# A change to a kernel

A Trainium2 kernel in raw Bass. Each change is traced through the code before it is run; then its result is given, and at the end why.

## The inputs

From the reference program:

~~~python
kernel_name = 'mk_adj_ffn_d1_adj_r2_4bbfc5'
~~~

The reference program's inputs, by name, type and shape:

~~~text
x: float32 [10000, 128]
adj: float32 [10000, 10000]
L0_gnn_item_feat: float32 [10000, 128]
L0_gnn_W_item: float32 [128, 128]
L0_gnn_b_item: float32 [128]
L0_gnn_W_user: float32 [128, 128]
L0_gnn_b_user: float32 [128]
L0_ffn_gate_w: float32 [128, 8]
L0_ffn_gate_b: float32 [8]
L0_ffn_w1: float32 [8, 128, 512]
L0_ffn_b1: float32 [8, 512]
L0_ffn_w2: float32 [8, 512, 128]
L0_ffn_b2: float32 [8, 128]
~~~

## The kernel

This version passes the check below. Parts that the changes do not touch are left out, as marked.

~~~python
from contextlib import ExitStack
import concourse.bass as bass
from concourse import mybir
ALU = mybir.AluOpType
ACT = mybir.ActivationFunctionType
AX = mybir.AxisListType
F32 = mybir.dt.float32
F32R = mybir.dt.float32r
U32 = mybir.dt.uint32
HID = 128
USERS = 10000
ITEMS = 10000
TILES = 4
TP = 125
BLOCK = TILES * TP
BLOCKS = USERS // BLOCK
FULL = ITEMS // 128
REM = ITEMS - FULL * 128
CHUNKS = FULL + 1
SIZES = [4] * 19 + [3]
GROUPS = len(SIZES)
FIRST = [sum(SIZES[:g]) for g in range(GROUPS)]
GMAX = max(SIZES)
RAW = 5
HI_RING = 4
LO_RING = 4
PER_RAW = GROUPS // RAW
PEEL = 4
COUNTED = BLOCKS - 3
assert sum(SIZES) == CHUNKS and GMAX <= 4 and BLOCKS * BLOCK == USERS
EXPERTS = 8
FF = 512
FC = FF // 128
CAP = -(-5 * USERS // (4 * EXPERTS))
SLOT_P = 98
UNIT = 4 * SLOT_P
UNITS_E = -(-CAP // UNIT)
SLOTS_E = UNITS_E * UNIT
SLOTS = EXPERTS * SLOTS_E
UNITS = EXPERTS * UNITS_E
RUN = 14
RUNS = SLOTS_E // RUN
EDGE = EXPERTS * RUN
assert SLOTS_E % RUN == 0 and max(RUNS, EDGE) <= TP
BODY = 2 * UNITS_E
LAG_IN, LAG_MID, LAG_Y, LAG_OUT = 1, 2, 3, 5
REC = 132
C_GATE, C_RSTD, C_NB, C_TOK = 128, 129, 130, 131
NO_TOKEN = 16384
BEYOND = 1.0e6
EPS = 1e-5
CLIP = 1.0e4
W2 = FC * HID + FC + 1
COLS = {}
_at = 0
for _name, _n in (("ident", 128), ("tri", TP), ("rev", TILES * EXPERTS), ("tok", 2 * TILES),
                  ("w_user", HID), ("gate_w", EXPERTS), ("gate_b", TILES * EXPERTS),
                  ("run_at", 1), ("run_no", EXPERTS), ("edge_of", EXPERTS),
                  ("starts", RUNS), ("edge_no", 1), ("edge_at", 1), ("b_user", 1)):
    COLS[_name] = (_at, _at + _n)
    _at += _n
NCONST = _at
def build(nc, adj_m, adj_r, items_t, x, consts, item_consts, w1, w2, rec_d, out):
    ctx = ExitStack()
    with ctx:
        def sb(name, shape, dt=F32):
            return ctx.enter_context(nc.sbuf_tensor(name, shape, dt))
        def sem(name):
            return ctx.enter_context(nc.semaphore(name))
        cst = sb("cst", [128, NCONST])
        def const(name, rows=128):
            a, b = COLS[name]
            return cst[0:rows, a:b]
        ident = const("ident")
        h_hi = sb("h_hi", [128, CHUNKS * HID], F32R)
        h_lo = sb("h_lo", [128, CHUNKS * HID], F32R)
        raw = sb("raw", [128, RAW, GMAX * BLOCK])
        a_hi = sb("a_hi", [128, HI_RING, GMAX * BLOCK], F32R)
        a_lo = sb("a_lo", [128, LO_RING, GMAX * BLOCK], F32R)
        early = sb("early", [128, max(3 * GMAX * HID, 2 * FF + 2 * W2)])
        items = early[:, 0:2 * GMAX * HID].rearrange("p (r n) -> p r n", r=2)
        zeros = early[:, 0:RUN * REC]
        h_raw = early[:, 2 * GMAX * HID:3 * GMAX * HID]
        xb = sb("xb", [TP, 2, TILES, HID])
        rows = sb("rows", [TP, TILES, HID])
        colsT = sb("colsT", [128, BLOCK])
        gnn = sb("gnn", [128, BLOCK])
        w_item, b_item = gnn[:, 0:HID], gnn[:, HID:2 * HID]
        rec = sb("rec", [TP, 2, TILES, REC])
        ones = sb("ones", [TP, TP])
        counts = sb("counts", [TP, EXPERTS])
        neghalf = sb("neghalf", [TP, TILES])
        st = sb("st", [TP, TILES, 6])
        mv = sb("mv", [TP, TILES, 2])
        ve = sb("ve", [TP, TILES])
        xst = sb("xst", [TP, TILES, 6])
        xmv = sb("xmv", [TP, TILES, 2])
        xve = sb("xve", [TP, TILES])
        xrs = sb("xrs", [TP, TILES])
        xnb = sb("xnb", [TP, TILES])
        carrier_dve = sb("carrier_dve", [1, 1])
        carrier_pool = sb("carrier_pool", [TP, 3])
        lg = sb("lg", [TP, TILES, EXPERTS])
        lgm = sb("lgm", [TP, TILES, EXPERTS])
        mx = sb("mx", [TP, TILES])
        ex = sb("ex", [TP, TILES, EXPERTS])
        exs = sb("exs", [TP, TILES])
        wmask = sb("wmask", [TP, TILES, EXPERTS])
        best = sb("best", [TP, TILES])
        oh = sb("oh", [TP, TILES, EXPERTS])
        run = sb("run", [TP, TILES, EXPERTS])
        place = sb("place", [TP, TILES, EXPERTS])
        placed = sb("placed", [TP, TILES, EXPERTS])
        pos1 = sb("pos1", [TP, TILES])
        drop = sb("drop", [TP, TILES])
        slotf = sb("slotf", [TP, TILES])
        slot = sb("slot", [TP, 2, TILES], U32)
        tok = sb("tok", [TP, 2, TILES])
        kept_out = sb("kept_out", [TP, 2, TILES], U32)
        over = sb("over", [TP, TILES])
        cut = sb("cut", [TP, EXPERTS])
        used = sb("used", [RUNS, EXPERTS])
        clear_runs = sb("clear_runs", [RUNS, EXPERTS], U32)
        cut_of = sb("cut_of", [EDGE, EXPERTS])
        begun = early[0:EDGE, RUN * REC:RUN * REC + RUNS]
        edge, runs_begun, edge_no, edge_slot, taken = (sb(name, [EDGE, 1]) for name in
                                                       ("edge", "runs_begun", "edge_no", "edge_slot", "taken"))
        clear_edge = sb("clear_edge", [EDGE, 1], U32)
        base = sb("base", [TP, TILES])
        wb1 = early[:, 0:2 * FF].rearrange("p (r n) -> p r n", r=2)
        wb2 = early[:, 2 * FF:2 * FF + 2 * W2].rearrange("p (r n) -> p r n", r=2)
        tail_at = [0]
        rawf = raw[:, :, :].rearrange("p r n -> p (r n)")
        def tail(rows, ring, *shape):
            n = 1
            for s in shape:
                n *= s
            a = tail_at[0]
            tail_at[0] += ring * n
            assert tail_at[0] <= RAW * GMAX * BLOCK
            v = rawf[0:rows, a:a + ring * n]
            if len(shape) == 1:
                return v.rearrange("p (r a) -> p r a", r=ring)
            return v.rearrange("p (r a b) -> p r a b", r=ring, a=shape[0])
        hm = tail(128, 2, FC, UNIT)
        recq = tail(SLOT_P, BODY, 4, REC)
        x2q = tail(SLOT_P, 2, 4, HID)
        x2q_hi, x2q_lo = (t[:, 0, 0:2 * UNIT].rearrange("p (r n) -> p r n", r=2) for t in (a_hi, a_lo))
        w1_hi, w1_lo = (t[:, 1, 0:2 * FF].rearrange("p (r n) -> p r n", r=2) for t in (a_hi, a_lo))
        yT = [t[:, 0:UNIT] for t in (gnn, colsT)]
        y = tail(SLOT_P, 1, 4, HID)
        ypos = xb[0:SLOT_P, 0, :, :].rearrange("p j d -> p (j d)").unsqueeze(1)
        yneg = xb[0:SLOT_P, 1, :, :].rearrange("p j d -> p (j d)").unsqueeze(1)
        ymask = rows[0:SLOT_P, :, :].rearrange("p j d -> p (j d)").unsqueeze(1)
        yout = tail(SLOT_P, 2, 4, HID)
        toki = sb("toki", [SLOT_P, BODY, 4], U32)
        bank = [ctx.enter_context(nc.psum_tensor(f"bank{i}", [128, 512], F32)) for i in range(8)]
        acc = bank[0:2]
        ps_gnn, ps_x, ps_g, ps_h0, ps_h1 = bank[2:7]
        ps_logit = ps_g[0:TP, 0:TILES * EXPERTS].rearrange("p (j e) -> p j e", j=TILES)
        ps_count = bank[7][0:TP, 0:EXPERTS]
        ps_total = bank[7][0:TP, EXPERTS:2 * EXPERTS]
        ps_h = [ps_h0, ps_h1]
        ps_mid, ps_in, ps_y, ps_out = bank[0:4], bank[4], bank[5], bank[6]
        consts_loaded = sem("consts_loaded")
        zeros_set = sem("zeros_set")
        total_done = sem("total_done")
        clear_runs_ready = sem("clear_runs_ready")
        clear_edge_ready = sem("clear_edge_ready")
        runs_cleared = sem("runs_cleared")
        edges_cleared = sem("edges_cleared")
        scattered = [sem(f"scattered{i}") for i in range(2)]
        passed_on = [sem(f"passed_on{i}") for i in range(2)]
        set_up = sem("set_up")
        items_loaded = [sem(f"items_loaded{i}") for i in range(2)]
        h_product = sem("h_product")
        h_biased = sem("h_biased")
        h_hi_ready = sem("h_hi_ready")
        h_lo_ready = sem("h_lo_ready")
        raw_loaded = [sem(f"raw_loaded{i}") for i in range(RAW)]
        hi_ready = sem("hi_ready")
        lo_ready = sem("lo_ready")
        hi_used = sem("hi_used")
        lo_used = sem("lo_used")
        x_loaded = [sem(f"x_loaded{i}") for i in range(2)]
        x_var = sem("x_var")
        x_rstd = sem("x_rstd")
        x_norm = sem("x_norm")
        xl_ready = sem("xl_ready")
        xl_turned = sem("xl_turned")
        xlT_ready = sem("xlT_ready")
        users_done = sem("users_done")
        gnn_ready = sem("gnn_ready")
        gnn_turned = sem("gnn_turned")
        x1_ready = sem("x1_ready")
        var_ready = sem("var_ready")
        rstd_ready = sem("rstd_ready")
        norm_ready = sem("norm_ready")
        x2_ready = sem("x2_ready")
        x2_turned = sem("x2_turned")
        x2T_ready = sem("x2T_ready")
        logits_done = sem("logits_done")
        shifted = sem("shifted")
        exp_done = sem("exp_done")
        run_ready = sem("run_ready")
        count_done = sem("count_done")
        slots_ready = sem("slots_ready")
        dve_chain = sem("dve_chain")
        dve_unused_chain = sem("dve_unused_chain")
        x_chain_done = sem("x_chain_done")
        x1_chain_done = sem("x1_chain_done")
        weights_loaded = [sem(f"weights_loaded{i}") for i in range(2)]
        recq_loaded = [sem(f"recq_loaded{i}") for i in range(BODY)]
        x2q_ready = sem("x2q_ready")
        x2q_turned = sem("x2q_turned")
        x2q_hi_ready = sem("x2q_hi_ready")
        x2q_lo_ready = sem("x2q_lo_ready")
        w1_hi_ready = sem("w1_hi_ready")
        w1_lo_ready = sem("w1_lo_ready")
        mid_done = sem("mid_done")
        hm_ready = sem("hm_ready")
        y_done = sem("y_done")
        yT_ready = sem("yT_ready")
        y_turned = sem("y_turned")
        yout_ready = sem("yout_ready")
        y_gated = sem("y_gated")
        y_parts = sem("y_parts")
# ... lines 228 to 230 left out
            def __init__(self, eng, s, per):
                self.eng, self.s, self.per, self.n, self.base = eng, s, per, 0, 0
            def round(self, r):
                assert self.n in (0, self.per), (self.n, self.per)
                self.n, self.base = 0, r * self.per
            def did(self, ins):
                ins.then_inc(self.s, 1)
                self.n += 1
            def link(self, ins):
                self.did(ins)
                self.eng.wait_ge(self.s, self.base + self.n)
        def blocks(eng, body):
            for i in range(PEEL // 2):
                for q in range(2):
                    body(i, q)
            with eng.Fori(PEEL // 2, BLOCKS // 2 - 1) as i:
                for q in range(2):
                    body(i, q)
            for q in range(2):
                body(BLOCKS // 2 - 1, q)
        def steps(eng, step):
            for k in range(BODY):
                step(0, k, k)
            with eng.Fori(1, UNITS // BODY) as i:
                for k in range(BODY):
                    step(i, k, None)
            for s in range(UNITS, UNITS + LAG_OUT):
                step(s // BODY, s % BODY, s)
        def has(at, lag):
            return at is None or 0 <= at - lag < UNITS
        def group_cols(g):
            return SIZES[g] * BLOCK
        def loads(b, g):
            extra = 1 if g % RAW == (GROUPS - 1) % RAW else 0
            return (b * (PER_RAW + extra) + g // RAW + 1 + (1 if g == GROUPS - 1 else 0)) * 16
        def wait_on_dve(dve, s, n):
            dve.wait_ge(s, n)
            nc.vector.memset(carrier_dve[:, :], 0.0)
        def wait_on_pool(pool, s, n, cell=0):
            pool.wait_ge(s, n)
            return nc.gpsimd.tensor_tensor(carrier_pool[:, cell:cell + 1], ones[:, 0:1], ones[:, 0:1], ALU.add)
        block = ctx.enter_context(nc.Block())
        @block.sync
        def _(sp):
            x_rows = x.rearrange("(r j) d -> r (j d)", j=TILES)
            parts = ((0, 112), (112, TP))
            def load_items(g):
                if g >= 2:
                    sp.wait_ge(h_product, g - 1)
                a = FIRST[g] * 128
                b = min(a + SIZES[g] * 128, ITEMS)
                sp.dma_start(items[:, g % 2, 0:b - a], items_t[:, a:b]).then_inc(items_loaded[g % 2], 16)
            def load_x(i, q):
                b = i * 2 + q
                for lo, hi in parts:
                    sp.dma_start(xb[lo:hi, q, :, :].rearrange("p j d -> p (j d)"),
                                 x_rows[bass.ds(b * TP + lo, hi - lo), :]).then_inc(x_loaded[q], 16)
            def body(i, q):
                b = i * 2 + q
                fixed = isinstance(b, int)
                for g in range(GROUPS):
                    if not fixed or b > 0 or g >= RAW:
                        sp.wait_ge(lo_ready, b * GROUPS + g - RAW + 1)
                    last = g == GROUPS - 1
                    n = (SIZES[g] - last) * BLOCK
                    a = FIRST[g] * BLOCK
                    adj_b = adj_m[b] if fixed else adj_m[bass.ds(b, 1), :, :].rearrange("o p n -> (o p) n")
                    sp.dma_start(raw[:, g % RAW, 0:n], adj_b[:, a:a + n],
                                 max_dma_last_dim=16384).then_inc(raw_loaded[g % RAW], 16)
                    if last:
                        rem_b = adj_r[b] if fixed else adj_r[bass.ds(b, 1), :, :].rearrange("o p n -> (o p) n")
                        sp.dma_start(raw[0:REM, g % RAW, n:n + BLOCK], rem_b).then_inc(raw_loaded[g % RAW], 16)
                    if fixed and b == 0 and g + 2 < GROUPS:
                        load_items(g + 2)
                    if fixed and b == 0 and g == 6:
                        load_x(0, 1)
                    if not fixed or 0 < b < BLOCKS - 1:
                        if g == 14:
                            sp.wait_ge(x1_ready, b)
                            load_x(i + q, 1 - q)
# ... lines 311 to 316 left out
            def load_weights(e, slot_, wait):
                if wait:
                    sp.wait_ge(yT_ready, (e - 1) * UNITS_E)
                w1_e = w1[bass.ds(e, 1), :, :].rearrange("o p n -> (o p) n")
                w2_e = w2[bass.ds(e, 1), :, :].rearrange("o p n -> (o p) n")
                sp.dma_start(wb1[:, slot_, :], w1_e).then_inc(weights_loaded[slot_], 16)
                sp.dma_start(wb2[:, slot_, :], w2_e).then_inc(weights_loaded[slot_], 16)
            rec_units = rec_d.rearrange("(r j) c -> r (j c)", j=4)
            def load_rec(q, k, wait):
                if wait:
                    sp.wait_ge(toki_ready, q - BODY + 1)
                    sp.wait_ge(yout_ready, q - BODY + 1)
                sp.dma_start(recq[:, k, :, :].rearrange("p j c -> p (j c)"),
                             rec_units[bass.ds(q * SLOT_P, SLOT_P), :]).then_inc(recq_loaded[k], 16)
# ... lines 331 to 349 left out
        def _(act):
            act.wait_ge(consts_loaded, 32)
            def h_high(g):
                act.wait_ge(h_biased, g + 1)
                a, n = FIRST[g] * HID, SIZES[g] * HID
                m = n - HID if g == GROUPS - 1 else n
                last = nc.scalar.copy(h_hi[:, a:a + m], h_raw[:, 0:m])
                if m < n:
                    last = nc.scalar.copy(h_hi[0:REM, a + m:a + n], h_raw[0:REM, m:n])
                last.then_inc(h_hi_ready, 1)
            def high(b, g):
                act.wait_ge(raw_loaded[g % RAW], loads(b, g))
                if not isinstance(b, int) or b > 0 or g >= HI_RING:
                    act.wait_ge(hi_used, b * GROUPS + g - HI_RING + 1)
                    act.wait_ge(lo_ready, b * GROUPS + g - HI_RING + 1)
                m = group_cols(g)
                nc.scalar.copy(a_hi[:, g % HI_RING, 0:m], raw[:, g % RAW, 0:m]).then_inc(hi_ready, 1)
            def take_gnn(n, q):
                act.wait_ge(lo_used, (n + 1) * GROUPS)
                if not isinstance(n, int) or n > 0:
                    act.wait_ge(gnn_turned, n)
                nc.scalar.activation(gnn[:, 0:BLOCK], acc[q][:, 0:BLOCK], ACT.Identity,
                                     bias=const("b_user")).then_inc(gnn_ready, 1)
            def normalize_x(b, q):
                act.wait_ge(x_norm, b + 1)
                if not isinstance(b, int) or b > 1:
                    act.wait_ge(x2_turned, b - 1)
                for j in range(TILES):
                    last = nc.scalar.activation(rows[:, j, :], xb[:, q, j, :], ACT.Identity,
                                                scale=xrs[:, j:j + 1], bias=xnb[:, j:j + 1])
                last.then_inc(xl_ready, 1)
            def take_xl(b):
                act.wait_ge(xl_turned, b + 1)
                if not isinstance(b, int) or b > 1:
                    act.wait_ge(logits_done, b - 1)
                nc.scalar.copy(colsT[:, :], ps_x[:, 0:BLOCK]).then_inc(xlT_ready, 1)
            def normalize_x1(n, q):
                act.wait_ge(norm_ready, n + 1)
                if not isinstance(n, int) or n < BLOCKS - 1:
                    act.wait_ge(xl_turned, n + 2)
                for j in range(TILES):
                    last = nc.scalar.activation(rows[:, j, :], rec[:, q, j, 0:HID], ACT.Identity,
                                                scale=rec[:, q, j, C_RSTD:C_RSTD + 1],
                                                bias=rec[:, q, j, C_NB:C_NB + 1])
                last.then_inc(x2_ready, 1)
            def take_x2(n):
                act.wait_ge(x2_turned, n + 1)
                if not isinstance(n, int) or n < BLOCKS - 1:
                    act.wait_ge(users_done, n + 2)
                nc.scalar.copy(colsT[:, :], ps_x[:, 0:BLOCK]).then_inc(x2T_ready, 1)
            def exps(m):
                act.wait_ge(shifted, m + 1)
                nc.scalar.activation(ex[:, :, :], lgm[:, :, :], ACT.Exp).then_inc(exp_done, 1)
            def body(i, q):
                b = i * 2 + q
                fixed = isinstance(b, int)
                for g in range(GROUPS):
                    high(b, g)
                    if fixed and b == 0 and g + 1 < GROUPS:
                        h_high(g + 1)
                    if g == 4 and (not fixed or b > 0):
                        take_gnn(b - 1, 1 - q)
                    if g == 6:
                        normalize_x(b, q)
                    if g == 7 and (not fixed or b > 1):
                        exps(b - 2)
                    if g == 12:
                        take_xl(b)
                    if g == 13 and (not fixed or b > 0):
                        normalize_x1(b - 1, 1 - q)
                    if g == 18 and (not fixed or b > 0):
                        take_x2(b - 1)
# ... lines 422 to 428 left out
            def bias_of(k, lag, col):
                return wb2[:, (k - lag) // UNITS_E % 2, FC * HID + col:FC * HID + col + 1]
# ... lines 431 to 467 left out
        def _(dve):
# ... lines 469 to 475 left out
            def each(t):
                return t[:, :].unsqueeze(2).broadcast_to([TP, TILES, EXPERTS])
            def h_bias(g):
# ... lines 479 to 481 left out
                n = SIZES[g]
                m = n - 1 if g == GROUPS - 1 else n
                last = v.tensor_tensor(h_raw[:, 0:m * HID].rearrange("p (c d) -> p c d", d=HID),
                                       ps_h[g % 2][:, 0:m * HID].rearrange("p (c d) -> p c d", d=HID),
# ... lines 486 to 490 left out
            def h_low(g):
                dve.wait_ge(h_hi_ready, g + 1)
                a, n = FIRST[g] * HID, SIZES[g] * HID
                m = n - HID if g == GROUPS - 1 else n
                last = v.tensor_tensor(h_lo[:, a:a + m], h_raw[:, 0:m], h_hi[:, a:a + m].bitcast(F32), ALU.subtract)
                if m < n:
                    last = v.tensor_tensor(h_lo[0:REM, a + m:a + n], h_raw[0:REM, m:n],
                                           h_hi[0:REM, a + m:a + n].bitcast(F32), ALU.subtract)
                last.then_inc(h_lo_ready, 1)
            def low(b, g):
                dve.wait_ge(hi_ready, b * GROUPS + g + 1)
                if not isinstance(b, int) or b > 0 or g >= LO_RING:
                    dve.wait_ge(lo_used, b * GROUPS + g - LO_RING + 1)
                m = group_cols(g)
                v.tensor_tensor(a_lo[:, g % LO_RING, 0:m], raw[:, g % RAW, 0:m],
                                a_hi[:, g % HI_RING, 0:m].bitcast(F32), ALU.subtract).then_inc(lo_ready, 1)
            def variance(rows_of, stats, means, out_var, own_chain, done):
                for j in range(TILES):
                    last = v.bn_stats(stats[:, j, :], rows_of[:, j, 0:HID])
                own_chain.did(last)
                wait_on_dve(dve, own_chain.s, own_chain.base + own_chain.n)
                for j in range(TILES):
                    last = v.bn_aggr(means[:, j, :], stats[:, j, :])
                own_chain.link(last)
                v.tensor_scalar(out_var[:, :].unsqueeze(2), means[:, :, 1:2], EPS, None,
                                ALU.add).then_inc(done, 1)
            def x_variance(i, q):
                b = i * 2 + q
                x_chain.round(b)
                dve.wait_ge(x_loaded[q], (i + 1) * 32)
                variance(xb[:, q, :, :], xst, xmv, xve, x_chain, x_var)
            def x_offset(b):
                dve.wait_ge(x_rstd, b + 1)
                if not isinstance(b, int) or b > 0:
                    dve.wait_ge(xl_ready, b)
                v.scalar_tensor_tensor(out=xnb[:, :].unsqueeze(2), in0=xmv[:, :, 0:1], scalar=-1.0,
                                       in1=xrs[:, :].unsqueeze(2), op0=ALU.mult,
                                       op1=ALU.mult).then_inc(x_norm, 1)
            def add_x(n, q, pairs):
                x1_chain.round(n)
                dve.wait_ge(gnn_turned, n + 1)
                if not isinstance(n, int) or n > 1:
                    dve.wait_ge(scattered[q], pairs * (TILES * 16))
                    dve.wait_ge(passed_on[q], pairs * (TILES * 16))
                v.scalar_tensor_tensor(out=rec[:, q, :, 0:HID],
                                       in0=ps_gnn[0:TP, :].rearrange("p (j d) -> p j d", j=TILES), scalar=0.0,
                                       in1=xb[:, q, :, :], op0=ALU.max, op1=ALU.add).then_inc(x1_ready, 1)
                dve.wait_ge(x1_ready, n + 1)
                variance(rec[:, q, :, :], st, mv, ve, x1_chain, var_ready)
            def x1_offset(n, q):
                dve.wait_ge(rstd_ready, n + 1)
                v.scalar_tensor_tensor(out=rec[:, q, :, C_NB:C_NB + 1], in0=mv[:, :, 0:1], scalar=-1.0,
                                       in1=rec[:, q, :, C_RSTD:C_RSTD + 1], op0=ALU.mult,
                                       op1=ALU.mult).then_inc(norm_ready, 1)
            def choose(n):
# ... lines 546 to 558 left out
                chain.link(v.tensor_tensor(run[:, 2, :], run[:, 1, :], oh[:, 2, :], ALU.add))
                v.tensor_tensor(run[:, 3, :], run[:, 2, :], oh[:, 3, :], ALU.add).then_inc(run_ready, 1)
            def find_unused():
                dve.wait_ge(total_done, 1)
                unused_chain.round(0)
                unused_chain.link(v.tensor_scalar(cut[:, :], ps_total, float(CAP), None, ALU.min))
                unused_chain.did(v.tensor_scalar(used[:, :], cut[0:RUNS, :], const("run_at", RUNS), BEYOND,
                                                 ALU.is_gt, ALU.mult))
                unused_chain.link(v.tensor_tensor(cut_of[:, :], cut[0:EDGE, :], const("edge_of", EDGE), ALU.mult))
                unused_chain.link(v.tensor_reduce(edge[:, :], cut_of[:, :], AX.X, ALU.add))
                v.tensor_tensor(clear_runs[:, :], used[:, :], const("run_no", RUNS),
                                ALU.add).then_inc(clear_runs_ready, 1)
            def find_edges():
                unused_chain.link(v.tensor_scalar(begun[:, :], const("starts", EDGE), edge[:, :], None, ALU.is_lt))
                unused_chain.link(v.tensor_reduce(runs_begun[:, :], begun[:, :], AX.X, ALU.add))
                unused_chain.did(v.tensor_scalar(edge_no[:, :], runs_begun[:, :], float(RUN), const("edge_no", EDGE),
                                                 ALU.mult, ALU.add))
                unused_chain.link(v.tensor_scalar(edge_slot[:, :], runs_begun[:, :], float(RUN),
                                                  const("edge_at", EDGE), ALU.mult, ALU.add))
                unused_chain.link(v.tensor_tensor(taken[:, :], edge[:, :], edge_no[:, :], ALU.is_gt))
                v.scalar_tensor_tensor(out=clear_edge[:, :], in0=taken[:, :], scalar=BEYOND,
                                       in1=edge_slot[:, :], op0=ALU.mult, op1=ALU.add).then_inc(clear_edge_ready, 1)
            def assign(n, q):
                dve.wait_ge(count_done, n + 1)
                dve.wait_ge(run_ready, n + 1)
                chain.link(v.tensor_tensor(place[:, :, :], run[:, :, :],
                                           ps_count.unsqueeze(1).broadcast_to([TP, TILES, EXPERTS]), ALU.add))
# ... lines 586 to 602 left out
            def body(i, q):
                b = i * 2 + q
                fixed = isinstance(b, int)
                for g in range(GROUPS):
                    low(b, g)
                    if fixed and b == 0 and g + 1 < GROUPS:
                        h_low(g + 1)
                    if fixed and b == 0 and g + 2 < GROUPS:
                        h_bias(g + 2)
                    if g == 1:
                        x_offset(b)
                    if g == 2 and (not fixed or b > 1):
                        choose(b - 2)
                    if g == 7 and (not fixed or b > 1):
                        assign(b - 2, q)
                    if g == 8 and (not fixed or b > 0):
                        add_x(b - 1, 1 - q, i + q - 1)
                    if g == 9 and fixed and b == BLOCKS - 1:
                        find_unused()
                    if g == 10 and (not fixed or b > 0):
                        x1_offset(b - 1, 1 - q)
                    if g == 11 and fixed and b == BLOCKS - 1:
                        find_edges()
                    if g == 19 and (not fixed or b < BLOCKS - 1):
                        x_variance(i + q, 1 - q)
# ... lines 628 to 642 left out
            x1_offset(BLOCKS - 1, 1)
            choose(BLOCKS - 1)
            assign(BLOCKS - 1, 1)
            def step(i, k, at):
                s = i * BODY + k
                if has(at, 0) and k % UNITS_E == 0:
                    e = k // UNITS_E
                    dve.wait_ge(w1_hi_ready, i * 2 + e + 1)
                    v.tensor_tensor(w1_lo[:, e, :], wb1[:, e, :], w1_hi[:, e, :].bitcast(F32),
                                    ALU.subtract).then_inc(w1_lo_ready, 1)
                if has(at, LAG_IN):
                    u = (k - LAG_IN) % 2
                    dve.wait_ge(x2q_hi_ready, s)
                    v.tensor_tensor(x2q_lo[:, u, :], ps_in[:, 0:UNIT], x2q_hi[:, u, :].bitcast(F32),
                                    ALU.subtract).then_inc(x2q_lo_ready, 1)
                if has(at, LAG_OUT):
                    u, r = (k - LAG_OUT) % 2, (k - LAG_OUT) % BODY
                    n = s - LAG_OUT
                    dve.wait_ge(y_turned, n + 1)
                    yf = y[:, 0, :, :].rearrange("p j d -> p (j d)")
                    if at is None or at > LAG_OUT:
                        dve.wait_ge(yout_ready, n)
                    v.tensor_tensor(y[:, 0, :, :], ps_out[0:SLOT_P, :].rearrange("p (j d) -> p j d", j=4),
                                    recq[:, r, :, C_GATE:C_GATE + 1].broadcast_to([SLOT_P, 4, HID]),
                                    ALU.mult).then_inc(y_gated, 1)
                    dve.wait_ge(y_gated, n + 1)
                    v.tensor_scalar(ypos[:, 0, :], yf, 0.0, CLIP, ALU.max, ALU.min)
                    v.tensor_scalar(yneg[:, 0, :], yf, 0.0, -CLIP, ALU.min, ALU.max)
                    v.tensor_scalar(ymask[:, 0, :].bitcast(U32), yf, 0.0, 0.0, ALU.mult,
                                    ALU.not_equal).then_inc(y_parts, 1)
                    dve.wait_ge(y_parts, n * 3 + 1)
                    v.tensor_tensor(ypos[:, 0, :], ypos[:, 0, :], yneg[:, 0, :], ALU.add).then_inc(y_parts, 1)
                    wait_on_dve(dve, y_parts, n * 3 + 2)
                    v.copy_predicated(yf, ymask[:, 0, :].bitcast(U32), ypos[:, 0, :]).then_inc(y_parts, 1)
                    dve.wait_ge(y_parts, n * 3 + 3)
                    if at is None or at - LAG_OUT >= 2:
                        dve.wait_ge(sent[u], (i * (BODY // 2) + (k - LAG_OUT) // 2) * 64)
                    v.tensor_tensor(yout[:, u, :, :], y[:, 0, :, :], recq[:, r, :, 0:HID],
                                    ALU.add).then_inc(yout_ready, 1)
            steps(dve, step)
        @block.gpsimd
        def _(pool):
            p = nc.gpsimd
            def x_scale(b):
                pool.wait_ge(x_var, b + 1)
                if not isinstance(b, int) or b > 0:
                    pool.wait_ge(xl_ready, b)
                p.tensor_tensor(xrs[:, :], xve[:, :], neghalf[:, :], ALU.pow).then_inc(x_rstd, 1)
            def x1_scale(n, q):
                pool.wait_ge(var_ready, n + 1)
                p.tensor_tensor(rec[:, q, :, C_RSTD:C_RSTD + 1], ve[:, :].unsqueeze(2),
                                neghalf[:, :].unsqueeze(2), ALU.pow).then_inc(rstd_ready, 1)
            def scatter(m, q):
                wait_on_pool(pool, slots_ready, m + 1, q)
                for j in range(TILES):
                    p.indirect_dma_start(rec_d, bass.IndirectOffsetOnAxis(ap=slot[:, q, j:j + 1], axis=0),
                                         rec[:, q, j, :], None, bounds_check=SLOTS - 1,
                                         oob_is_err=False).then_inc(scattered[q], 16)
                for j in range(TILES):
                    p.indirect_dma_start(out, bass.IndirectOffsetOnAxis(ap=kept_out[:, q, j:j + 1], axis=0),
                                         rec[:, q, j, 0:HID], None, bounds_check=USERS - 1,
                                         oob_is_err=False).then_inc(passed_on[q], 16)
            def set_zeros():
                pool.wait_ge(h_lo_ready, GROUPS)
                p.memset(zeros[0:TP, :], 0.0).then_inc(zeros_set, 1)
                pool.wait_ge(zeros_set, 1)
            def clear_edges():
                pool.wait_ge(clear_edge_ready, 1)
                p.indirect_dma_start(rec_d, bass.IndirectOffsetOnAxis(ap=clear_edge[:, :], axis=0),
                                     zeros[0:EDGE, 0:REC], None, bounds_check=SLOTS - 1,
                                     oob_is_err=False).then_inc(edges_cleared, 16)
            def clear_slots():
                pool.wait_ge(clear_runs_ready, 1)
                for e in range(EXPERTS):
                    p.indirect_dma_start(rec_d.rearrange("(n r) c -> n (r c)", r=RUN),
                                         bass.IndirectOffsetOnAxis(ap=clear_runs[:, e:e + 1], axis=0),
                                         zeros[0:RUNS, :], None, bounds_check=SLOTS // RUN - 1,
                                         oob_is_err=False).then_inc(runs_cleared, 16)
            def body(i, q):
                b = i * 2 + q
                fixed = isinstance(b, int)
                if not fixed or b > 1:
                    scatter(b - 2, q)
                if not fixed or b > 0:
                    x1_scale(b - 1, 1 - q)
                if fixed and b == BLOCKS - 1:
                    clear_edges()
                    clear_slots()
                if not fixed or b < BLOCKS - 1:
                    x_scale(b + 1)
            pool.wait_ge(set_up, 4)
            x_scale(0)
            body(0, 0)
            set_zeros()
            body(0, 1)
            for i in range(1, PEEL // 2):
                for q in range(2):
                    body(i, q)
            with pool.Fori(PEEL // 2, BLOCKS // 2 - 1) as i:
                for q in range(2):
                    body(i, q)
            for q in range(2):
                body(BLOCKS // 2 - 1, q)
            x1_scale(BLOCKS - 1, 1)
            pool.wait_ge(edges_cleared, 16)
            pool.wait_ge(runs_cleared, EXPERTS * 16)
            scatter(BLOCKS - 2, 0)
            scatter(BLOCKS - 1, 1)
            def step(i, k, at):
                n = i * BODY + (k - LAG_OUT)
                if has(at, LAG_OUT):
                    pool.wait_ge(toki_ready, n + 1)
                    pool.wait_ge(yout_ready, n + 1)
                if has(at, LAG_OUT - 1):
                    r = (k - LAG_OUT + 1) % BODY
                    wait_on_pool(pool, recq_loaded[r], (i + (k - LAG_OUT + 1) // BODY + 1) * 16, 2)
                    p.tensor_scalar(toki[:, r, :].unsqueeze(2), recq[:, r, :, C_TOK:C_TOK + 1],
                                    float(NO_TOKEN), None, ALU.add).then_inc(toki_ready, 1)
                if has(at, LAG_OUT):
                    for j in range(4):
                        p.indirect_dma_start(out, bass.IndirectOffsetOnAxis(
                            ap=toki[:, (k - LAG_OUT) % BODY, j:j + 1], axis=0),
                            yout[:, (k - LAG_OUT) % 2, j, :], None, bounds_check=USERS - 1,
                            oob_is_err=False).then_inc(sent[(k - LAG_OUT) % 2], 16)
            steps(pool, step)
        @block.tensor
        def _(pe):
            def h_chunks(g):
                pe.wait_ge(items_loaded[g % 2], 16 * (g // 2 + 1))
                if g >= 2:
                    pe.wait_ge(h_biased, g - 1)
                for c in range(SIZES[g]):
                    m = REM if FIRST[g] + c == FULL else 128
                    last = nc.tensor.matmul(ps_h[g % 2][0:m, c * HID:(c + 1) * HID],
                                            items[:, g % 2, c * 128:c * 128 + m], w_item,
                                            start=True, stop=True)
                last.then_inc(h_product, 1)
            def high_part(b, q, g):
                fixed = isinstance(b, int)
                if fixed and b == 0:
                    pe.wait_ge(h_hi_ready, g + 1)
                    pe.wait_ge(h_lo_ready, g + 1)
                elif g == 0 and (not fixed or b > 1):
                    pe.wait_ge(gnn_ready, b - 1)
                pe.wait_ge(hi_ready, b * GROUPS + g + 1)
                for c in range(SIZES[g]):
                    m = REM if FIRST[g] + c == FULL else 128
                    k = FIRST[g] + c
                    a = a_hi[0:m, g % HI_RING, c * BLOCK:(c + 1) * BLOCK]
                    nc.tensor.matmul(acc[q][:, 0:BLOCK], h_hi[0:m, k * HID:(k + 1) * HID], a,
                                     start=(k == 0), stop=False)
                    last = nc.tensor.matmul(acc[q][:, 0:BLOCK], h_lo[0:m, k * HID:(k + 1) * HID], a,
                                            start=False, stop=False)
                last.then_inc(hi_used, 1)
            def low_part(b, q, g):
                pe.wait_ge(lo_ready, b * GROUPS + g + 1)
                for c in range(SIZES[g]):
                    m = REM if FIRST[g] + c == FULL else 128
                    k = FIRST[g] + c
                    last = nc.tensor.matmul(acc[q][:, 0:BLOCK], h_hi[0:m, k * HID:(k + 1) * HID],
                                            a_lo[0:m, g % LO_RING, c * BLOCK:(c + 1) * BLOCK],
                                            start=False, stop=(k == CHUNKS - 1))
                last.then_inc(lo_used, 1)
            def turn_x(b):
                pe.wait_ge(xl_ready, b + 1)
                if not isinstance(b, int) or b > 1:
                    pe.wait_ge(x2T_ready, b - 1)
                for j in range(TILES):
                    last = nc.tensor.transpose(ps_x[:, j * TP:(j + 1) * TP], rows[:, j, :], ident[0:TP, 0:TP])
                last.then_inc(xl_turned, 1)
            def users(b, q):
                pe.wait_ge(xlT_ready, b + 1)
                nc.tensor.matmul(acc[q][:, 0:BLOCK], const("w_user"), colsT[:, :], start=False,
                                 stop=False).then_inc(users_done, 1)
            def turn_gnn(n):
                pe.wait_ge(gnn_ready, n + 1)
                if not isinstance(n, int) or n > 0:
                    pe.wait_ge(x1_ready, n)
                for j in range(TILES):
                    last = nc.tensor.transpose(ps_gnn[0:TP, j * HID:(j + 1) * HID], gnn[:, j * TP:(j + 1) * TP],
                                               ident)
                last.then_inc(gnn_turned, 1)
            def turn_x2(n):
                pe.wait_ge(x2_ready, n + 1)
                if not isinstance(n, int) or n < BLOCKS - 1:
                    pe.wait_ge(xlT_ready, n + 2)
                for j in range(TILES):
                    last = nc.tensor.transpose(ps_x[:, j * TP:(j + 1) * TP], rows[:, j, :], ident[0:TP, 0:TP])
                last.then_inc(x2_turned, 1)
            def logits(n):
                pe.wait_ge(x2T_ready, n + 1)
                for j in range(TILES):
                    last = nc.tensor.matmul(ps_logit[:, j, :], colsT[:, j * TP:(j + 1) * TP], const("gate_w"),
                                            start=True, stop=True)
                last.then_inc(logits_done, 1)
            def count(m):
                pe.wait_ge(run_ready, m + 1)
                nc.tensor.matmul(ps_count, const("tri", TP), run[:, 3, :], start=True, stop=False)
                nc.tensor.matmul(ps_count, ones[:, :], counts[:, :], start=False, stop=True).then_inc(count_done, 1)
            def total(m):
                nc.tensor.matmul(ps_total, ones[:, :], run[:, 3, :], start=True, stop=False)
                nc.tensor.matmul(ps_total, ones[:, :], counts[:, :], start=False, stop=True).then_inc(total_done, 1)
            def body(i, q):
                b = i * 2 + q
                fixed = isinstance(b, int)
                for g in range(GROUPS):
                    if fixed and b == 0 and g + 2 < GROUPS:
                        h_chunks(g + 2)
                    high_part(b, q, g)
                    if g > 0:
                        low_part(b, q, g - 1)
                    elif not fixed or b > 0:
                        low_part(b - 1, 1 - q, GROUPS - 1)
                    if g == 4 and (not fixed or b > 1):
                        if fixed and b == BLOCKS - 1:
                            total(b - 2)
                        count(b - 2)
                    if g == 5 and (not fixed or b > 0):
                        turn_gnn(b - 1)
                    if g == 8:
                        turn_x(b)
                    if g == 14:
                        users(b, q)
                    if g == 15 and (not fixed or b > 0):
                        turn_x2(b - 1)
                    if g == 18 and (not fixed or b > 0):
                        logits(b - 1)
            pe.wait_ge(consts_loaded, 32)
            pe.wait_ge(set_up, 4)
            h_chunks(0)
            h_chunks(1)
            blocks(pe, body)
            low_part(BLOCKS - 1, 1, GROUPS - 1)
            count(BLOCKS - 2)
            turn_gnn(BLOCKS - 1)
            turn_x2(BLOCKS - 1)
            logits(BLOCKS - 1)
            count(BLOCKS - 1)
            def step(i, k, at):
                s = i * BODY + k
                if has(at, LAG_IN):
                    pe.wait_ge(x2q_ready, s)
                    if at is None or at > LAG_IN:
                        pe.wait_ge(x2q_lo_ready, s - 1)
                    for j in range(4):
                        last = nc.tensor.transpose(ps_in[:, j * SLOT_P:(j + 1) * SLOT_P],
                                                   x2q[:, (k - LAG_IN) % 2, j, :], ident[0:SLOT_P, 0:SLOT_P])
                    last.then_inc(x2q_turned, 1)
                if has(at, LAG_OUT):
                    pe.wait_ge(yT_ready, s - LAG_OUT + 1)
                    if at is None or at > LAG_OUT:
                        pe.wait_ge(y_gated, s - LAG_OUT)
                    for j in range(4):
                        last = nc.tensor.transpose(ps_out[0:SLOT_P, j * HID:(j + 1) * HID],
                                                   yT[(k - LAG_OUT) % 2][:, j * SLOT_P:(j + 1) * SLOT_P], ident)
                    last.then_inc(y_turned, 1)
                if has(at, LAG_MID):
                    w, u = (k - LAG_MID) // UNITS_E % 2, (k - LAG_MID) % 2
                    pe.wait_ge(w1_lo_ready, i * 2 + (k - LAG_MID) // UNITS_E + 1)
                    pe.wait_ge(x2q_lo_ready, s - 1)
                    for f in range(FC):
                        if at is None or at > LAG_MID:
                            pe.wait_ge(hm_ready, (s - 3) * FC + f + 1)
                        cols = slice(f * 128, (f + 1) * 128)
                        mid = ps_mid[f][:, 0:UNIT]
                        nc.tensor.matmul(mid, w1_hi[:, w, cols], x2q_hi[:, u, :], start=True, stop=False)
                        nc.tensor.matmul(mid, w1_lo[:, w, cols], x2q_hi[:, u, :], start=False, stop=False)
                        nc.tensor.matmul(mid, w1_hi[:, w, cols], x2q_lo[:, u, :], start=False,
                                         stop=True).then_inc(mid_done, 1)
                if has(at, LAG_Y):
                    w = (k - LAG_Y) // UNITS_E % 2
                    pe.wait_ge(weights_loaded[w], (i + (k - LAG_Y) // BODY + 1) * 32)
                    pe.wait_ge(hm_ready, (s - 2) * FC)
                    if at is None or at > LAG_Y:
                        pe.wait_ge(yT_ready, s - 3)
                    for f in range(FC):
                        last = nc.tensor.matmul(ps_y[:, 0:UNIT], wb2[:, w, f * HID:(f + 1) * HID],
                                                hm[:, (k - LAG_Y) % 2, f, :], start=(f == 0), stop=(f == FC - 1))
                    last.then_inc(y_done, 1)
            steps(pe, step)
def kernel(x, adj, L0_gnn_item_feat, L0_gnn_W_item, L0_gnn_b_item, L0_gnn_W_user, L0_gnn_b_user,
           L0_ffn_gate_w, L0_ffn_gate_b, L0_ffn_w1, L0_ffn_b1, L0_ffn_w2, L0_ffn_b2):
    import numpy as np
    import concourse.bacc as bacc
    from concourse.bass_utils import run_bass_kernel_spmd
    adj_t = np.asarray(adj).reshape(BLOCKS, TP, TILES, ITEMS).transpose(0, 3, 2, 1)
    adj_m = np.ascontiguousarray(
        adj_t[:, :FULL * 128].reshape(BLOCKS, FULL, 128, TILES, TP).transpose(0, 2, 1, 3, 4)
    ).reshape(BLOCKS, 128, FULL * BLOCK)
    adj_r = np.ascontiguousarray(adj_t[:, FULL * 128:]).reshape(BLOCKS, REM, BLOCK)
    consts = np.zeros((128, NCONST), np.float32)
    def put(name, a):
        lo, hi = COLS[name]
        consts[:a.shape[0], lo:hi] = a
    q = np.arange(TP)
    put("ident", np.eye(128, dtype=np.float32))
    put("tri", (q[:, None] < q[None, :]).astype(np.float32))
    put("rev", np.tile((EXPERTS - np.arange(EXPERTS)).astype(np.float32), (TP, TILES)))
    tok = q[:, None] * TILES + np.arange(TILES)[None, :] - BLOCK
    put("tok", np.concatenate([tok - NO_TOKEN, tok + BEYOND], axis=1).astype(np.float32))
    put("w_user", np.asarray(L0_gnn_W_user).T)
    put("gate_w", np.asarray(L0_ffn_gate_w))
    put("gate_b", np.tile(np.asarray(L0_ffn_gate_b), (TP, TILES)))
    e = np.arange(EXPERTS)
    put("run_at", (np.arange(RUNS) * RUN).astype(np.float32)[:, None])
    put("run_no", (e[None, :] * (SLOTS_E // RUN) + np.arange(RUNS)[:, None]).astype(np.float32))
    r = np.arange(EDGE)
    put("edge_of", (r[:, None] // RUN == e[None, :]).astype(np.float32))
    put("starts", np.tile((np.arange(RUNS) * RUN).astype(np.float32), (EDGE, 1)))
    put("edge_no", (r % RUN - RUN).astype(np.float32)[:, None])
    put("edge_at", (r // RUN * SLOTS_E + r % RUN - RUN).astype(np.float32)[:, None])
    put("b_user", np.asarray(L0_gnn_b_user).reshape(HID, 1))
    arrays = {
        "adj_m": adj_m,
        "adj_r": adj_r,
        "items_t": np.ascontiguousarray(np.asarray(L0_gnn_item_feat).T),
        "x": np.ascontiguousarray(np.asarray(x)),
        "consts": consts,
        "item_consts": np.concatenate([np.asarray(L0_gnn_W_item).T, np.tile(np.asarray(L0_gnn_b_item), (128, 1))],
                                      axis=1),
        "w1": np.ascontiguousarray(np.asarray(L0_ffn_w1)),
        "w2": np.concatenate([
            np.asarray(L0_ffn_w2).reshape(EXPERTS, FC, 128, HID).transpose(0, 2, 1, 3).reshape(EXPERTS, 128, FC * HID),
            np.asarray(L0_ffn_b1).reshape(EXPERTS, FC, 128).transpose(0, 2, 1),
            np.asarray(L0_ffn_b2).reshape(EXPERTS, HID, 1)], axis=2),
    }
    nc = bacc.Bacc("TRN2", target_bir_lowering=False, num_devices=1)
    aps = [nc.dram_tensor(name, a.shape, mybir.dt.from_np(a.dtype), kind="ExternalInput").ap()
           for name, a in arrays.items()]
    rec_d = nc.dram_tensor("records", (SLOTS, REC), F32, kind="Internal").ap()
    out = nc.dram_tensor("out", (USERS, HID), F32, kind="ExternalOutput").ap()
    build(nc, *aps, rec_d, out)
    r = run_bass_kernel_spmd(nc, [arrays], core_ids=[0])
    return r.results[0]["out"]
~~~

## The check

Each version is built for the chip and then run in the instruction-level simulator with its race detector on. The run must end, and the outputs must be finite and agree with the reference within bounds. A version can fail by a data race, a semaphore race, a deadlock, NaN or inf, wrong values, a read of memory that it has not written, or a refusal by the build. The simulator fills memory that was never written with NaN and refuses most reads of bytes that still belong to an earlier tile.

## Change 1, to the kernel above

~~~diff
--- before.py
+++ after.py
@@ -24,6 +24,7 @@
 RAW = 5
 HI_RING = 4
 LO_RING = 4
+BEHIND = 2
 PER_RAW = GROUPS // RAW
 PEEL = 4
 COUNTED = BLOCKS - 3
@@ -840,6 +841,7 @@
                 nc.tensor.matmul(ps_count, const("tri", TP), run[:, 3, :], start=True, stop=False)
                 nc.tensor.matmul(ps_count, ones[:, :], counts[:, :], start=False, stop=True).then_inc(count_done, 1)
             def total(m):
+                pe.wait_ge(run_ready, m + 1)
                 nc.tensor.matmul(ps_total, ones[:, :], run[:, 3, :], start=True, stop=False)
                 nc.tensor.matmul(ps_total, ones[:, :], counts[:, :], start=False, stop=True).then_inc(total_done, 1)
             def body(i, q):
@@ -849,10 +851,10 @@
                     if fixed and b == 0 and g + 2 < GROUPS:
                         h_chunks(g + 2)
                     high_part(b, q, g)
-                    if g > 0:
-                        low_part(b, q, g - 1)
+                    if g >= BEHIND:
+                        low_part(b, q, g - BEHIND)
                     elif not fixed or b > 0:
-                        low_part(b - 1, 1 - q, GROUPS - 1)
+                        low_part(b - 1, 1 - q, GROUPS + g - BEHIND)
                     if g == 4 and (not fixed or b > 1):
                         if fixed and b == BLOCKS - 1:
                             total(b - 2)
@@ -872,7 +874,8 @@
             h_chunks(0)
             h_chunks(1)
             blocks(pe, body)
-            low_part(BLOCKS - 1, 1, GROUPS - 1)
+            for g in range(GROUPS - BEHIND, GROUPS):
+                low_part(BLOCKS - 1, 1, g)
             count(BLOCKS - 2)
             turn_gnn(BLOCKS - 1)
             turn_x2(BLOCKS - 1)
~~~

### Trace

1. The diff, in order:
   - A constant `BEHIND = 2`.
   - `total` gains `pe.wait_ge(run_ready, m + 1)` before it reads `run`, `counts` and writes `ps_total` (bank 7).
   - `body` on the tensor queue issues `low_part` two groups late instead of one. This touches `a_lo`, `h_hi`, `acc` (banks 0 and 1), `lo_ready` and `lo_used`.
   - The tail after `blocks` issues low groups 18 and 19 of block 19 instead of only 19.

2. Is each low group issued once, in order? In block 0, g=0 and g=1 fail both branches, g=2 gives group 0, and g=19 gives group 17. Block 1 with g=0 gives `low_part(0, 0, 18)` and g=1 gives `(0, 0, 19)`. The same holds in the `Fori` for block b-1 with `1 - q`. The last block leaves 18 and 19, which the new loop covers. The total is 400 calls, so `lo_used` ends at 400 and still reaches b*20+g+1 after group g.

3. Does a late group read a reused slot? Group 18 uses slot 2 and group 19 slot 3; 20 is a multiple of 4, so the DVE's slots agree. `low(b, g)` waits for `lo_used` at b*20+g-3, which is group g-4 finished. `low(b, 2)` waits for b*20-1, group 18 of b-1. The wait counts groups, so the lag cannot make it pass early.

4. Can the ring stall? `low(b, g)` needs `low_part` g-4, issued in step g-2 after `high_part(g-2)`. That needs `high(b, g-2)`, which needs `hi_used` and `lo_ready` through group g-6. Each link goes to an older group. For g=10, the chain is PE step 8, ACT group 8, DVE group 4. It closes with room.

5. Block 0 also threads item products. DVE trip g runs `low`, `h_low(g+1)`, `h_bias(g+2)`. With g=6, `low(0, 6)` needs `low_part` 2 in PE step 4. That step needs `h_chunks(6)`, hence `h_biased` 5 (`h_bias(4)`, DVE trip 2), and `h_lo_ready` 5 (`h_low(4)`, trip 3). SP's item 6 comes in its trip 4, needing `lo_ready` 0 and `h_product` 5. No link points forward.

6. Can two blocks mix in `acc`? In block b, `high_part` writes `acc[q]` with `start=(k == 0)`, while late lows 18 and 19 write `acc[1 - q]`, a different bank. The Trainium skill's PSUM page limits the `start` clearing to the output's bank, so the older sum survives. `take_gnn(b-1)` waits for `lo_used` at b*20, now reached in PE step 1. ACT has issued `high(b, 4)` by then and step 1 needs only `high(b, 1)`, so no cycle arises. `high_part(b, q, 0)` for b>1 waits for `gnn_ready` b-1, the read of block b-2.

7. What did the old low wait cover? In step 4, `low_part(b, 3)` waited for `lo_ready` b*20+4, after `choose(b-2)` on the in-order DVE. Now group 2 gives b*20+3, from `low(b, 2)`, before `choose`. Does `total(17)` read `run` early? The new wait is for 18, incremented by the last write of `run[:, 3, :]` in `choose(17)`; DVE `low(19, 2)` precedes it and needs only group 18 of block 18, issued in PE step 0. `count` has its own equal wait. Neither closes a cycle.

8. `counts` and `ps_count`: their updates and reads in `assign(b-3)` precede `choose(b-2)` on DVE, so `run_ready` covers them too, although `assign` and `choose` are partly left out. `total` precedes `count` on PE, and `assign(17)` waits for `count_done`. `find_unused` waits for `total_done`; the later `count(18)` write of bank 7 waits for `run_ready` 19, from `choose(18)` after `find_unused`.

9. Other PE work: `turn_gnn` waits for `gnn_ready` and `x1_ready`; `turn_x` for `xl_ready` and `x2T_ready`; `users` for `xlT_ready`; `turn_x2` for `x2_ready` and `xlT_ready`. `logits(b-1)` overwrites `ps_logit` after step 4's `run_ready` wait, which follows `choose(b-2)`. In the tail, `count(18)` guards `logits(19)` likewise. None leaned on a low wait.

10. The tail's reuse of `a_hi` and `a_lo` slots 0 and 1: groups 16 and 17 end in steps 18 and 19. The closing `take_gnn(19)` call lies among left-out lines, but `turn_gnn(19)` needs its `gnn_ready`, which needs `lo_used` 400. DVE's expert writes follow `x1_offset(19)`, downstream of that.

11. The riskiest access is `total` reading `run[:, 3, :]`; `pe.wait_ge(run_ready, m + 1)` closes it. Slots, banks and counts hold on every trip traced. The forecast is a pass, with left-out lines the remaining doubt.

Verdict before the run: it passes the check (chance of passing: 93 in 100).

### Result

The version passed the check. It also gave the right result on a Trainium2 chip.

## Why change 1 passed

A near version failed with a data race:

~~~text
RaceCondition: Single-core race (core 0)
READ(run) without proper synchronization with prior op WRITE(run) which is DVE instruction #1285, but this READ is only synchronized with DVE instructions through #1274.
Prior Instruction I-3569 : DVE TensorTensor wait:S[dve_chain]>=366 out=[dt.float32@run_set+24:[[32, 125], [1, 8]]] in=[dt.float32@run_set+16:[[32, 125], [1, 8]], dt.float32@oh_set+24:[[32, 125], [1, 8]]] op=AluOpType.add  update:S[run_ready]++1
[cut]
~~~

From that version to this one:

~~~diff
--- before.py
+++ after.py
@@ -842,4 +842,5 @@
                 nc.tensor.matmul(ps_count, ones[:, :], counts[:, :], start=False, stop=True).then_inc(count_done, 1)
             def total(m):
+                pe.wait_ge(run_ready, m + 1)
                 nc.tensor.matmul(ps_total, ones[:, :], run[:, 3, :], start=True, stop=False)
                 nc.tensor.matmul(ps_total, ones[:, :], counts[:, :], start=False, stop=True).then_inc(total_done, 1)
~~~

The change delays each low product to `low_part(b, q, g - BEHIND)`. The easiest place to break is the tensor queue at `g == 4` of the last block, where `total(b - 2)` reads `run[:, 3, :]`.

With a lag of one, `low_part` of group 3 ran just before it and waited for `lo_ready` at b*20+4. The DVE body issues `low(b, 3)` after `choose(b - 2)`, so that wait also covered the write of `run`. With a lag of two the step waits only for b*20+3, from `low(b, 2)`, issued before `choose`. `count` has its own `run_ready` wait, but comes after `total`.

The added `pe.wait_ge(run_ready, m + 1)` waits for 18, the increment on the last add of `choose(17)`. The near version differs by that line alone. Its message names I-3569, a DVE add into `run` that carries `S[run_ready]++1`, as instruction #1285, with the read synchronized only through #1274. The reader is not printed; it is likely the first matmul of `total`.

The rule, from the message and the code: a read of what another engine wrote needs a wait that reaches its own producer. The `a_lo` ring holds because `low` waits on `lo_used`, which counts finished groups whatever the lag.

The trace in hindsight. The forecast was right. Step 7 decided it: the low wait falls from b*20+4 to b*20+3, and the new wait for 18 closes the gap. Step 5 has one slip: "needing `lo_ready` 0". In block 0 trip 4 the condition `g >= RAW` is false, so SP issues no such wait; its conclusion stands. The other counts recompute as written. Step 8 relies on unprinted lines for the update of `counts` and for the place of `choose(18)`, step 9 for where `ps_logit` is read, and step 10 for the closing `take_gnn(19)`. The passing run settles these doubts for the simulator, and the chip run gave the right result.

To carry over. When a consumer's position in a software pipeline moves, check which unrelated reads its old wait covered through in-order issue on the producing engine, and whether each such read now has a wait that reaches its own producer.
